# A change to a kernel

A Trainium2 kernel in Tile for eight cores. Each change is traced through the code before it is run; then its result is given, and at the end why.

## The inputs

From the reference program:

~~~python
kernel_name = 'mk_macaron_d1_jaxref_r8_394cdf'
~~~

The reference program's inputs, by name, type and shape, before any split over the cores:

~~~text
L0_attn_x: bfloat16 [8, 512, 256]
L0_attn_Wq: bfloat16 [256, 2048]
L0_attn_bq: bfloat16 [2048]
L0_attn_Wk: bfloat16 [256, 512]
L0_attn_bk: bfloat16 [512]
L0_attn_Wv: bfloat16 [256, 512]
L0_attn_bv: bfloat16 [512]
L0_attn_Wo: bfloat16 [2048, 256]
L0_attn_bo: bfloat16 [256]
L0_ffn_weight: bfloat16 [256, 256]
L0_ffn_bias: bfloat16 [256]
L0_ffn_ln_gamma: bfloat16 [256]
L0_ffn_ln_beta: bfloat16 [256]
~~~

## The kernel

This version passes the check below.

~~~python
import numpy as np
import ml_dtypes
import concourse.bass as bass
from concourse import mybir
from concourse.libnrt import Fabric, PhysicalAddress
from concourse.replica_groups import logical_to_physical_core_id
F32 = mybir.dt.float32
BF16 = mybir.dt.bfloat16
ACT = mybir.ActivationFunctionType
ALU = mybir.AluOpType
AX = mybir.AxisListType
S, E, NQ, NKV, HD = 512, 256, 16, 4, 128
WIN = 64
EPS = 1e-5
ENG = {mybir.EngineType.PE, mybir.EngineType.Activation, mybir.EngineType.DVE}
GROUPS = [list(range(8))]
def input_shard_spec():
    return {"L0_attn_x": (("core_a", "core_b", "hbm"), None, None)}
def _tables():
    half = HD // 2
    freqs = 1.0 / 10000.0 ** (2.0 * np.arange(half, dtype=np.float64) / HD)
    ang = freqs[:, None] * np.arange(S, dtype=np.float64)[None, :]
    cos, sin = np.cos(ang), np.sin(ang)
    c2 = np.repeat(cos, 2, 0)
    s2 = np.repeat(sin, 2, 0)
    s2[1::2] *= -1.0
    kk = np.arange(128)[:, None]
    r = np.arange(64)[None, :]
    band = ((kk >= r) & (kk <= r + WIN)).astype(np.float64)
    first = band * (kk >= 64)
    masks = np.concatenate([first, band, band, band, band], 1)
    ident = np.eye(128)
    swap = np.zeros((128, 128))
    for p in range(128):
        swap[p ^ 1, p] = 1.0
    return np.concatenate([c2, s2, masks, ident, swap], 1).astype(ml_dtypes.bfloat16)
T_COS, T_SIN, T_MASK, T_ID, T_SW, T_N = 0, 512, 1024, 1344, 1472, 1600
def kernel(tc, ins, outs):
    nc = tc.nc
    out = outs[0]
    x_in = ins["L0_attn_x"]
    tabs_d = nc.inline_tensor(_tables(), name="tabs")
    from contextlib import ExitStack
    with ExitStack() as es:
        wp = es.enter_context(tc.sbuf_pool(name="weights", bufs=1))
        ap_ = es.enter_context(tc.sbuf_pool(name="acts", bufs=1))
        rp = es.enter_context(tc.sbuf_pool(name="rot", bufs=3))
        ps = es.enter_context(tc.psum_pool(name="psum", bufs=2))
        nc.scalar.preload_act_table_set("natural_log_exp_and_others")
        x_sb = wp.tile([128, 4, 256], BF16, name="x_sb")
        xr = x_in[0].rearrange("(i p) e -> p i e", p=128)
        fw = wp.tile([128, 2, 256], BF16, name="fw")
        tabs = wp.tile([128, T_N], BF16, name="tabs_sb")
        rows = wp.tile([24, 128], BF16, name="rows")
        bias_bc = wp.tile([128, 256], BF16, name="bias_bc")
        bo_bc = wp.tile([128, 256], BF16, name="bo_bc")
        bv_bc = wp.tile([128, 512], BF16, name="bv_bc")
        wq = wp.tile([128, 2, 2048], BF16, name="wq")
        wk = wp.tile([128, 2, 512], BF16, name="wk")
        wv = wp.tile([128, 2, 512], BF16, name="wv")
        wo = wp.tile([128, 16, 256], BF16, name="wo")
        nc.sync.dma_start(out=fw[:], in_=ins["L0_ffn_weight"].rearrange("(c p) i -> p c i", p=128))
        nc.scalar.dma_start(out=x_sb[:, 0:2, :], in_=xr[:, 0:2, :])
        nc.sync.dma_start(out=tabs[:, T_MASK:T_N], in_=tabs_d[:, T_MASK:T_N])
        nc.scalar.dma_start(out=rows[20:22, :], in_=ins["L0_ffn_ln_gamma"].rearrange("(c p) -> c p", p=128))
        nc.sync.dma_start(out=rows[22:24, :], in_=ins["L0_ffn_ln_beta"].rearrange("(c p) -> c p", p=128))
        nc.sync.dma_start(out=rows[0:16, :], in_=ins["L0_attn_bq"].rearrange("(h d) -> h d", d=128))
        nc.scalar.dma_start(out=rows[16:20, :], in_=ins["L0_attn_bk"].rearrange("(h d) -> h d", d=128))
        nc.sync.dma_start(out=x_sb[:, 2:4, :], in_=xr[:, 2:4, :])
        nc.gpsimd.dma_start(out=bias_bc[:], in_=ins["L0_ffn_bias"][:].partition_broadcast(128))
        nc.sync.dma_start(out=wk[:], in_=ins["L0_attn_Wk"].rearrange("(c p) n -> p c n", p=128))
        nc.sync.dma_start(out=tabs[:, 0:T_MASK], in_=tabs_d[:, 0:T_MASK])
        wq_r = ins["L0_attn_Wq"].rearrange("(c p) n -> p c n", p=128)
        nc.sync.dma_start(out=wq[:, :, 0:512], in_=wq_r[:, :, 0:512])
        nc.sync.dma_start(out=wv[:], in_=ins["L0_attn_Wv"].rearrange("(c p) n -> p c n", p=128))
        nc.gpsimd.dma_start(out=bv_bc[:], in_=ins["L0_attn_bv"][:].partition_broadcast(128))
        nc.gpsimd.dma_start(out=bo_bc[:], in_=ins["L0_attn_bo"][:].partition_broadcast(128))
        for g in range(1, 4):
            nc.sync.dma_start(out=wq[:, :, g * 512:(g + 1) * 512], in_=wq_r[:, :, g * 512:(g + 1) * 512])
        wo_r = ins["L0_attn_Wo"].rearrange("(h p) n -> p h n", p=128)
        for g in range(2):
            nc.sync.dma_start(out=wo[:, g * 8:(g + 1) * 8, :], in_=wo_r[:, g * 8:(g + 1) * 8, :])
        ident = tabs[:, T_ID:T_ID + 128]
        swap = tabs[:, T_SW:T_SW + 128]
        onesf = wp.tile([128, 128], F32, name="onesf")
        nc.vector.memset(onesf[:], 1.0)
        e1 = wp.tile([128, 2], F32, name="e1")
        nc.vector.memset(e1[:, 0:1], EPS * EPS)
        nc.vector.memset(e1[:, 1:2], EPS)
        ones32 = wp.tile([128, 32], BF16, name="ones32")
        nc.vector.memset(ones32[:], 1.0)
        x1 = ap_.tile([128, 4, 256], F32, name="x1")
        x1b = ap_.tile([128, 4, 256], F32, name="x1b")
        x2 = ap_.tile([128, 4, 256], F32, name="x2")
        x2b = ap_.tile([128, 4, 256], F32, name="x2b")
        x3 = ap_.tile([128, 4, 256], BF16, name="x3")
        recv = [ap_.tile([128, 7, 2, 256], BF16, name=f"recv{h}") for h in range(2)]
        xnT = ap_.tile([128, 2, S], BF16, name="xnT")
        krot = ap_.tile([128, NKV, 64 + S], BF16, name="krot")
        ksw = ap_.tile([128, NKV, 64 + S], BF16, name="ksw")
        nc.gpsimd.memset(krot[:, :, 0:64], 0.0)
        nc.gpsimd.memset(ksw[:, :, 0:64], 0.0)
        v_al = ap_.tile([128, 4, 512], BF16, name="v_al")
        v_sh = ap_.tile([128, 4, 512], BF16, name="v_sh")
        nc.gpsimd.memset(v_sh[0:64, 0, :], 0.0)
        stats = ap_.tile([128, 12, 6], F32, name="stats")
        mv = ap_.tile([128, 12, 2], F32, name="mv")
        rstd = ap_.tile([128, 12, 2], F32, name="rstd")
        warm = wp.tile([128, 8], BF16, name="warm")
        nc.gpsimd.partition_broadcast(warm[:], ones32[0:1, 0:8])
        def stat(stage, src, t):
            k = stage * 4 + t
            nc.vector.bn_stats(stats[:, k, :], src[:, t, :])
            nc.vector.bn_aggr(mv[:, k, :], stats[:, k, :])
        def scale(stage, t, double):
            k = stage * 4 + t
            nc.scalar.activation(rstd[:, k, 0:1], mv[:, k, 1:2], ACT.Ln, bias=e1[:, 0:1] if double else e1[:, 1:2], scale=1.0 + EPS if double else 1.0)
            nc.scalar.activation(rstd[:, k, 1:2], rstd[:, k, 0:1], ACT.Exp, scale=-0.5)
        def xhat(stage, src, t):
            k = stage * 4 + t
            xh = rp.tile([128, 256], BF16, name="xh")
            nc.vector.tensor_scalar(out=xh[:], in0=src[:, t, :], scalar1=mv[:, k, 0:1], scalar2=rstd[:, k, 1:2], op0=ALU.subtract, op1=ALU.mult)
            return xh
        def tpose(xh, dst, ptag):
            tp = ps.tile([128, 2, 128], BF16, name="tp", tag=ptag)
            for c in range(2):
                nc.tensor.transpose(tp[:, c, :], xh[:, c * 128:(c + 1) * 128], ident)
            nc.scalar.copy(dst, tp[:])
        asum = wp.tile([128, 2], F32, name="asum")
        junk = wp.tile([128, 256], BF16, name="junk")
        nc.vector.tensor_reduce(out=asum[:, 0:1], in_=fw[:, 0, :], axis=AX.X, op=ALU.add, apply_absolute_value=True)
        nc.scalar.activation(junk[:], fw[:, 1, :], ACT.Abs, accum_out=asum[:, 1:2])
        tot = ps.tile([128, 1], F32, name="tot", tag="o")
        for c in range(2):
            nc.tensor.matmul(tot[:], onesf[:], asum[:, c:c + 1], start=(c == 0), stop=(c == 1))
        wraw_ps = ps.tile([128, 2, 256], BF16, name="wraw_ps", tag="s")
        for ic in range(2):
            for oc in range(2):
                nc.tensor.transpose(wraw_ps[:, ic, oc * 128:(oc + 1) * 128], fw[:, oc, ic * 128:(ic + 1) * 128], ident)
        wraw = wp.tile([128, 2, 256], BF16, name="wraw")
        nc.scalar.copy(wraw[:], wraw_ps[:])
        bT_ps = ps.tile([128, 24], BF16, name="bT_ps", tag="s")
        nc.tensor.transpose(bT_ps[:], rows[:], ident[0:24, 0:24])
        bT = wp.tile([128, 24], F32, name="bT")
        nc.scalar.copy(bT[:], bT_ps[:])
        gbT = wp.tile([128, 4], F32, name="gbT")
        nc.scalar.mul(gbT[:], bT_ps[:, 20:24], -0.5)
        betaB = wp.tile([128, 2, 128], BF16, name="betaB")
        for c in range(2):
            nc.scalar.mul(betaB[:, c, :], onesf[:], gbT[:, 2 + c:3 + c])
        stat(0, x_sb, 0)
        stat(0, x_sb, 1)
        thr = wp.tile([128, 2], F32, name="thr")
        nc.vector.tensor_scalar(out=thr[:, 0:1], in0=tot[:], scalar1=0.5 / 65536.0, scalar2=0.5 * EPS, op0=ALU.mult, op1=ALU.add)
        nc.vector.tensor_scalar(out=thr[:, 1:2], in0=tot[:], scalar1=-0.5 / 65536.0, scalar2=-0.5 * EPS, op0=ALU.mult, op1=ALU.add)
        scale(0, 0, True)
        scale(0, 1, True)
        pos = wp.tile([128, 2, 256], BF16, name="pos")
        nc.vector.tensor_scalar(out=pos[:], in0=wraw[:], scalar1=thr[:, 0:1], scalar2=None, op0=ALU.is_gt)
        nwT = wp.tile([128, 2, 256], BF16, name="nwT")
        nc.vector.scalar_tensor_tensor(out=nwT[:], in0=wraw[:], scalar=thr[:, 1:2], in1=pos[:], op0=ALU.is_lt, op1=ALU.subtract)
        wT = wp.tile([128, 2, 256], BF16, name="wT")
        for c in range(2):
            nc.vector.tensor_scalar_mul(wT[:, c, :], nwT[:, c, :], gbT[:, c:c + 1])
        xhT = ap_.tile([128, 2, S], BF16, name="xhT")
        tpose(xhat(0, x_sb, 0), xhT[:, :, 0:128], "o")
        tpose(xhat(0, x_sb, 1), xhT[:, :, 128:256], "o")
        fb_ps = ps.tile([128, 256], F32, name="fb_ps", tag="q")
        for c in range(2):
            nc.tensor.matmul(fb_ps[:], betaB[:, c, :], nwT[:, c, :], start=(c == 0), stop=(c == 1))
        fb = wp.tile([128, 256], F32, name="fb")
        nc.vector.scalar_tensor_tensor(out=fb[:], in0=bias_bc[:], scalar=0.5, in1=fb_ps[:], op0=ALU.mult, op1=ALU.add)
        def ffn1(t):
            f = ps.tile([128, 256], F32, name="f", tag="s")
            nc.tensor.matmul(f[:], ident, x_sb[:, t, :], start=True, stop=False)
            for c in range(2):
                nc.tensor.matmul(f[:], xhT[:, c, t * 128:(t + 1) * 128], wT[:, c, :], start=False, stop=(c == 1))
            nc.vector.tensor_add(x1[:, t, :], f[:], fb[:])
        for t in range(2):
            ffn1(t)
            stat(1, x1, t)
            scale(1, t, False)
            tpose(xhat(1, x1, t), xnT[:, :, t * 128:(t + 1) * 128], "o")
        stat(0, x_sb, 2)
        stat(0, x_sb, 3)
        scale(0, 2, True)
        scale(0, 3, True)
        cos_t = tabs[:, T_COS:T_COS + S]
        sin_t = tabs[:, T_SIN:T_SIN + S]
        wq_v = wq[:].rearrange("p c (h d) -> p c h d", d=HD)
        wk_v = wk[:].rearrange("p c (h d) -> p c h d", d=HD)
        def proj(w, h0, bcol, dst, tsl):
            for hh in range(2):
                qp = ps.tile([128, 2, 256], F32, name="qp", tag="q")
                for j in range(2):
                    for c in range(2):
                        nc.tensor.matmul(qp[:, j, :], w[:, c, h0 + 2 * hh + j], xnT[:, c, tsl], start=(c == 0), stop=(c == 1))
                for j in range(2):
                    k = 2 * hh + j
                    nc.scalar.activation(dst[:, k, :], qp[:, j, :], ACT.Identity, bias=bT[:, bcol + k:bcol + k + 1])
        def k_proj(hf):
            tsl = slice(hf * 256, hf * 256 + 256)
            kr = rp.tile([128, NKV, 256], BF16, name="qa")
            proj(wk_v, 0, 16, kr, tsl)
            u1 = rp.tile([128, NKV, 256], BF16, name="t1")
            u2 = rp.tile([128, NKV, 256], BF16, name="t2")
            for kh in range(2):
                hs = slice(2 * kh, 2 * kh + 2)
                nc.vector.tensor_mul(u1[:, hs], kr[:, hs], cos_t[:, None, tsl].to_broadcast([128, 2, 256]))
                nc.vector.tensor_mul(u2[:, hs], kr[:, hs], sin_t[:, None, tsl].to_broadcast([128, 2, 256]))
            return u1, u2
        def k_rot(hf, u):
            u1, u2 = u
            t0 = hf * 256
            for kh in range(2):
                hs = slice(2 * kh, 2 * kh + 2)
                kp2 = ps.tile([128, 2, 256], F32, name="kp2", tag="q")
                nc.tensor.matmul(kp2[:], ident, u1[:, hs, :], start=True, stop=False)
                nc.tensor.matmul(kp2[:], swap, u2[:, hs, :], start=False, stop=True)
                nc.scalar.copy(krot[:, hs, 64 + t0:64 + t0 + 256], kp2[:])
                for a in range(2):
                    b = 1 - a
                    nc.sync.dma_start(out=ksw[a::2, hs, 64 + t0:64 + t0 + 256], in_=krot[b::2, hs, 64 + t0:64 + t0 + 256])
        def v_proj(t, ptag):
            vp = ps.tile([128, 512], F32, name="vp", tag=ptag)
            for c in range(2):
                nc.tensor.matmul(vp[:], xnT[:, c, t * 128:(t + 1) * 128], wv[:, c, :], start=(c == 0), stop=(c == 1))
            nc.vector.tensor_add(v_al[:, t, :], vp[:], bv_bc[:])
            nc.sync.dma_start(out=v_sh[64:128, t, :], in_=v_al[0:64, t, :])
            if t < 3:
                nc.sync.dma_start(out=v_sh[0:64, t + 1, :], in_=v_al[64:128, t, :])
        T, PP, R, O = {}, {}, {}, {}
        wacc = {}
        def q_proj(s):
            hf, kv = divmod(s, 4)
            tsl = slice(hf * 256, hf * 256 + 256)
            qa = rp.tile([128, 4, 256], BF16, name="qa")
            proj(wq_v, kv * 4, kv * 4, qa, tsl)
            T[s] = qa, rp.tile([128, 4, 256], BF16, name="t1"), rp.tile([128, 4, 256], BF16, name="t2")
        def q_rot(s, which):
            tsl = slice(s // 4 * 256, s // 4 * 256 + 256)
            tab = sin_t if which else cos_t
            nc.vector.tensor_mul(T[s][1 + which][:], T[s][0][:], tab[:, None, tsl].to_broadcast([128, 4, 256]))
        def scores(s):
            hf, kv = divmod(s, 4)
            t0 = hf * 256
            _, t1, t2 = T.pop(s)
            P = PP[s] = rp.tile([128, 4, 4, 64], BF16, name="P")
            sps = []
            for bh in range(2):
                sp = ps.tile([128, 2, 256], F32, name="sp", tag="s")
                sps.append(sp)
                for j in range(2):
                    b = 2 * bh + j
                    kb = t0 + b * 64
                    nc.tensor.matmul(sp[:, j, :], krot[:, kv, kb:kb + 128], t1[:, :, b * 64:b * 64 + 64], start=True, stop=False)
                    nc.tensor.matmul(sp[:, j, :], ksw[:, kv, kb:kb + 128], t2[:, :, b * 64:b * 64 + 64], start=False, stop=True)
                nc.scalar.activation(P[:, 2 * bh:2 * bh + 2], sp[:].rearrange("p b (h q) -> p b h q", h=4), ACT.Exp, scale=HD ** -0.5)
        def mask(s, bh):
            hf, kv = divmod(s, 4)
            Pv = PP[s][:, 2 * bh:2 * bh + 2]
            m0 = T_MASK + 64 * (2 * bh + (1 if hf else 0))
            mk = tabs[:, m0:m0 + 128].rearrange("p (b q) -> p b q", b=2)[:, :, None, :].to_broadcast([128, 2, 4, 64])
            nc.vector.tensor_mul(Pv, Pv, mk)
        def sums(s):
            P = PP[s]
            sm = ps.tile([128, 256], F32, name="sm", tag="m", bufs=1)
            for b in range(4):
                nc.tensor.matmul(sm[32 * b:32 * b + 32, :], ones32[:], P[:, b], start=True, stop=True, tile_position=(0, 32 * b))
            R4 = rp.tile([128, 256], BF16, name="R4")
            lns = rp.tile([128, 256], F32, name="lns")
            nc.scalar.activation(lns[:], sm[:], ACT.Ln)
            nc.scalar.activation(R4[:], lns[:], ACT.Exp, scale=-1.0)
            Rb = R[s] = rp.tile([128, 4, 256], BF16, name="Rb")
            for b in range(4):
                nc.gpsimd.partition_broadcast(Rb[:, b, :], R4[32 * b:32 * b + 1, :])
        def av(s, bh):
            hf, kv = divmod(s, 4)
            P = PP[s]
            op = ps.tile([128, 2, 256], F32, name="op", tag="o")
            for j in range(2):
                b = 2 * bh + j
                gb_ = hf * 4 + b
                vt = v_al if gb_ % 2 else v_sh
                nc.tensor.matmul(op[:, j, :], vt[:, gb_ // 2, kv * 128:(kv + 1) * 128], P[:, b], start=True, stop=True)
            return op
        def normalize(s, bh, op):
            if bh == 0:
                O[s] = rp.tile([128, 4, 256], BF16, name="OT")
            ov = O[s][:, :, bh * 128:(bh + 1) * 128].rearrange("p h (b q) -> p b h q", b=2)
            nc.vector.tensor_mul(ov, op[:].rearrange("p b (h q) -> p b h q", h=4), R[s][:, 2 * bh:2 * bh + 2, :].rearrange("p b (h q) -> p b h q", h=4))
        def outp(s):
            hf, kv = divmod(s, 4)
            OT = O.pop(s)
            if kv == 0:
                wacc[hf] = ps.tile([128, 2, 256], F32, name="wacc", tag="w", bufs=1)
            w = wacc[hf]
            for j in range(2):
                for h in range(4):
                    nc.tensor.matmul(w[:, j, :], OT[:, h, j * 128:(j + 1) * 128], wo[:, kv * 4 + h, :],
                                     start=(kv == 0 and h == 0 and j == 0), stop=(kv == 3 and h == 3), skip_group_check=True)
        x2T = ap_.tile([128, 2, S], BF16, name="x2T")
        def end_a(hf):
            for j in range(2):
                t = 2 * hf + j
                nc.vector.tensor_add(x2[:, t, :], wacc[hf][:, j, :], x1b[:, t, :])
                stat(2, x2, t)
                scale(2, t, True)
        def end_b(hf):
            for j in range(2):
                t = 2 * hf + j
                tpose(xhat(2, x2, t), x2T[:, :, t * 128:(t + 1) * 128], "q")
                nc.vector.tensor_add(x2b[:, t, :], x2[:, t, :], fb[:])
        def end_c(hf):
            for j in range(2):
                t = 2 * hf + j
                f = ps.tile([128, 256], F32, name="f", tag="q")
                for c in range(2):
                    nc.tensor.matmul(f[:], x2T[:, c, t * 128:(t + 1) * 128], wT[:, c, :], start=(c == 0), stop=(c == 1))
                nc.vector.tensor_add(x3[:, t, :], f[:], x2b[:, t, :])
        def send(cc, hf):
            for arm in tc.SwitchCoreId([mybir.EngineType.Pool], n=128):
                r = arm.logical % 8
                if r == 0:
                    if hf == 0:
                        cc.wait_entry_barrier(synchronizes=[])
                    cc.wait_inc(cc.sems[hf], 3 * 16 + 4 * 8, acquire=[recv[hf][:]])
                    continue
                tgt = PhysicalAddress.from_phys(logical_to_physical_core_id(arm.logical - r))
                pa = arm.pa
                mask_ = Fabric.Trn2.get_dma_mask(pa.rid, int(pa.se_id), tgt.rid, int(tgt.se_id))
                cc.remote_dma(recv[hf][:, r - 1, :, :], x3[:, 2 * hf:2 * hf + 2, :], remote_sem=cc.sems[hf],
                              pid=tgt.pnc, routing_id=tgt.rid, dma_engine_mask=mask_)
        def store(pid, hf):
            with tc.If(pid == 0):
                nc.sync.dma_start(out=out[0, hf * 256:(hf + 1) * 256, :].rearrange("(i p) e -> p i e", p=128), in_=x3[:, 2 * hf:2 * hf + 2, :])
                for i in range(2):
                    tk = hf * 256 + i * 128
                    nc.sync.dma_start(out=out[1:8, tk:tk + 128, :].rearrange("r p e -> p r e"), in_=recv[hf][:, :, i, :])
        u = k_proj(0)
        q_proj(0)
        k_rot(0, u)
        q_rot(0, 0)
        q_rot(0, 1)
        v_proj(0, "o")
        v_proj(1, "o")
        q_proj(1)
        for t in (2, 3):
            tpose(xhat(0, x_sb, t), xhT[:, :, t * 128:(t + 1) * 128], "o")
        for t in (0, 1):
            nc.vector.tensor_add(x1b[:, t, :], x1[:, t, :], bo_bc[:])
        q_rot(1, 0)
        q_rot(1, 1)
        for t in (2, 3):
            ffn1(t)
        for t in (2, 3):
            stat(1, x1, t)
            scale(1, t, False)
        hold = {}
        with tc.collective(replica_groups=GROUPS, shared_outs=[recv[0][:], recv[1][:]], sems=2) as cc:
            for s in range(9):
                ops = []
                if True:
                    if s < 8:
                        scores(s)
                    if s >= 1:
                        ops = [av(s - 1, 0), av(s - 1, 1)]
                    if s == 0:
                        for t in (2, 3):
                            tpose(xhat(1, x1, t), xnT[:, :, t * 128:(t + 1) * 128], "o")
                    if s < 6:
                        q_proj(s + 2)
                    for bh in range(2):
                        if s < 8:
                            mask(s, bh)
                        if s >= 1:
                            normalize(s - 1, bh, ops[bh])
                    if s == 0:
                        hold["u"] = k_proj(1)
                    if s == 1:
                        k_rot(1, hold["u"])
                        for t in (2, 3):
                            v_proj(t, "o")
                    if s == 5:
                        end_b(0)
                    if s < 8:
                        sums(s)
                    if s < 6:
                        q_rot(s + 2, 0)
                        q_rot(s + 2, 1)
                    if s == 2:
                        for t in (2, 3):
                            nc.vector.tensor_add(x1b[:, t, :], x1[:, t, :], bo_bc[:])
                    if s == 5:
                        end_c(0)
                    if s >= 1:
                        outp(s - 1)
                    if s == 4:
                        end_a(0)
                if s == 6:
                    send(cc, 0)
            if True:
                end_a(1)
                end_b(1)
                end_c(1)
            send(cc, 1)
        pid = nc.sync.partition_id()
        store(pid, 0)
        store(pid, 1)
~~~

## The check

Each version is built for the chip and then run in the instruction-level simulator with its race detector on. The run must end, and the outputs must be finite and agree with the reference within bounds. A version can fail by a data race, a semaphore race, a deadlock, NaN or inf, wrong values, a read of memory that it has not written, or a refusal by the build. The simulator fills memory that was never written with NaN and refuses most reads of bytes that still belong to an earlier tile. Tile gives a tile its slot at its first write; tiles of one tag take their slots in the order in which the code first writes them, while other ready work may be reordered; a deadlock over slots is found when the kernel is built.

## Change 1, to the kernel above

~~~diff
--- before.py
+++ after.py
@@ -13,6 +13,7 @@
 WIN = 64
 EPS = 1e-5
 ENG = {mybir.EngineType.PE, mybir.EngineType.Activation, mybir.EngineType.DVE}
+LOW, HIGH = float((127 - 60) << 23), 1.0
 GROUPS = [list(range(8))]
 def input_shard_spec():
     return {"L0_attn_x": (("core_a", "core_b", "hbm"), None, None)}
@@ -33,8 +34,10 @@
     swap = np.zeros((128, 128))
     for p in range(128):
         swap[p ^ 1, p] = 1.0
-    return np.concatenate([c2, s2, masks, ident, swap], 1).astype(ml_dtypes.bfloat16)
-T_COS, T_SIN, T_MASK, T_ID, T_SW, T_N = 0, 512, 1024, 1344, 1472, 1600
+    addm = np.zeros((128, 256))
+    addm[:64] = np.concatenate([np.where(first.T > 0, 0.0, -1e30), np.where(band.T > 0, 0.0, -1e30)], 1)
+    return np.concatenate([c2, s2, masks, ident, swap, addm], 1).astype(ml_dtypes.bfloat16)
+T_COS, T_SIN, T_MASK, T_ID, T_SW, T_ADD, T_N = 0, 512, 1024, 1344, 1472, 1600, 1856
 def kernel(tc, ins, outs):
     nc = tc.nc
     out = outs[0]
@@ -61,7 +64,7 @@
         wo = wp.tile([128, 16, 256], BF16, name="wo")
         nc.sync.dma_start(out=fw[:], in_=ins["L0_ffn_weight"].rearrange("(c p) i -> p c i", p=128))
         nc.scalar.dma_start(out=x_sb[:, 0:2, :], in_=xr[:, 0:2, :])
-        nc.sync.dma_start(out=tabs[:, T_MASK:T_N], in_=tabs_d[:, T_MASK:T_N])
+        nc.sync.dma_start(out=tabs[:, T_MASK:T_ADD], in_=tabs_d[:, T_MASK:T_ADD])
         nc.scalar.dma_start(out=rows[20:22, :], in_=ins["L0_ffn_ln_gamma"].rearrange("(c p) -> c p", p=128))
         nc.sync.dma_start(out=rows[22:24, :], in_=ins["L0_ffn_ln_beta"].rearrange("(c p) -> c p", p=128))
         nc.sync.dma_start(out=rows[0:16, :], in_=ins["L0_attn_bq"].rearrange("(h d) -> h d", d=128))
@@ -74,6 +77,7 @@
         nc.sync.dma_start(out=wq[:, :, 0:512], in_=wq_r[:, :, 0:512])
         nc.sync.dma_start(out=wv[:], in_=ins["L0_attn_Wv"].rearrange("(c p) n -> p c n", p=128))
         nc.gpsimd.dma_start(out=bv_bc[:], in_=ins["L0_attn_bv"][:].partition_broadcast(128))
+        nc.gpsimd.dma_start(out=tabs[:, T_ADD:T_N], in_=tabs_d[:, T_ADD:T_N])
         nc.gpsimd.dma_start(out=bo_bc[:], in_=ins["L0_attn_bo"][:].partition_broadcast(128))
         for g in range(1, 4):
             nc.sync.dma_start(out=wq[:, :, g * 512:(g + 1) * 512], in_=wq_r[:, :, g * 512:(g + 1) * 512])
@@ -106,6 +110,13 @@
         stats = ap_.tile([128, 12, 6], F32, name="stats")
         mv = ap_.tile([128, 12, 2], F32, name="mv")
         rstd = ap_.tile([128, 12, 2], F32, name="rstd")
+        t1h = [ap_.tile([128, NKV, 4, 256], BF16, name=f"t1h{h}") for h in range(2)]
+        t2h = [ap_.tile([128, NKV, 4, 256], BF16, name=f"t2h{h}") for h in range(2)]
+        otf = ap_.tile([128, NQ, 256], BF16, name="otf")
+        chk = ap_.tile([128, 16], F32, name="chk")
+        bad = ap_.tile([128, 8], F32, name="bad")
+        badb = ap_.tile([128, 2], BF16, name="badb")
+        flag = ap_.tile([1, 2], mybir.dt.int32, name="flag")
         warm = wp.tile([128, 8], BF16, name="warm")
         nc.gpsimd.partition_broadcast(warm[:], ones32[0:1, 0:8])
         def stat(stage, src, t):
@@ -236,11 +247,11 @@
             tsl = slice(hf * 256, hf * 256 + 256)
             qa = rp.tile([128, 4, 256], BF16, name="qa")
             proj(wq_v, kv * 4, kv * 4, qa, tsl)
-            T[s] = qa, rp.tile([128, 4, 256], BF16, name="t1"), rp.tile([128, 4, 256], BF16, name="t2")
+            T[s] = qa, t1h[hf][:, kv], t2h[hf][:, kv]
         def q_rot(s, which):
             tsl = slice(s // 4 * 256, s // 4 * 256 + 256)
             tab = sin_t if which else cos_t
-            nc.vector.tensor_mul(T[s][1 + which][:], T[s][0][:], tab[:, None, tsl].to_broadcast([128, 4, 256]))
+            nc.vector.tensor_mul(T[s][1 + which], T[s][0][:], tab[:, None, tsl].to_broadcast([128, 4, 256]))
         def scores(s):
             hf, kv = divmod(s, 4)
             t0 = hf * 256
@@ -268,6 +279,9 @@
             for b in range(4):
                 nc.tensor.matmul(sm[32 * b:32 * b + 32, :], ones32[:], P[:, b], start=True, stop=True, tile_position=(0, 32 * b))
             R4 = rp.tile([128, 256], BF16, name="R4")
+            smi = sm[:].bitcast(mybir.dt.int32)
+            nc.vector.tensor_reduce(out=chk[:, s:s + 1], in_=smi, axis=AX.X, op=ALU.max)
+            nc.vector.tensor_reduce(out=chk[:, 8 + s:9 + s], in_=smi, axis=AX.X, op=ALU.min)
             lns = rp.tile([128, 256], F32, name="lns")
             nc.scalar.activation(lns[:], sm[:], ACT.Ln)
             nc.scalar.activation(R4[:], lns[:], ACT.Exp, scale=-1.0)
@@ -300,10 +314,11 @@
                     nc.tensor.matmul(w[:, j, :], OT[:, h, j * 128:(j + 1) * 128], wo[:, kv * 4 + h, :],
                                      start=(kv == 0 and h == 0 and j == 0), stop=(kv == 3 and h == 3), skip_group_check=True)
         x2T = ap_.tile([128, 2, S], BF16, name="x2T")
-        def end_a(hf):
+        def end_a(hf, w=None):
+            w = wacc[hf] if w is None else w
             for j in range(2):
                 t = 2 * hf + j
-                nc.vector.tensor_add(x2[:, t, :], wacc[hf][:, j, :], x1b[:, t, :])
+                nc.vector.tensor_add(x2[:, t, :], w[:, j, :], x1b[:, t, :])
                 stat(2, x2, t)
                 scale(2, t, True)
         def end_b(hf):
@@ -318,6 +333,52 @@
                 for c in range(2):
                     nc.tensor.matmul(f[:], x2T[:, c, t * 128:(t + 1) * 128], wT[:, c, :], start=(c == 0), stop=(c == 1))
                 nc.vector.tensor_add(x3[:, t, :], f[:], x2b[:, t, :])
+        def flagged(hf):
+            nc.vector.tensor_scalar(out=bad[:, 0:4], in0=chk[:, 4 * hf:4 * hf + 4], scalar1=HIGH, scalar2=None, op0=ALU.is_gt)
+            nc.vector.tensor_scalar(out=bad[:, 4:8], in0=chk[:, 8 + 4 * hf:12 + 4 * hf], scalar1=LOW, scalar2=None, op0=ALU.is_lt)
+            nc.vector.tensor_reduce(out=badb[:, hf:hf + 1], in_=bad[:], axis=AX.X, op=ALU.max)
+            cnt = ps.tile([1, 1], F32, name="cnt", tag="m", bufs=1)
+            nc.tensor.matmul(cnt[:], badb[:, hf:hf + 1], ones32[:, 0:1], start=True, stop=True)
+            nc.vector.tensor_copy(flag[0:1, hf:hf + 1], cnt[:])
+            return nc.values_load(flag[0:1, hf:hf + 1], engines=(mybir.EngineType.PE, mybir.EngineType.Activation, mybir.EngineType.DVE))
+        def redo(hf):
+            t0 = hf * 256
+            for kv in range(NKV):
+                for b in range(4):
+                    kb = t0 + b * 64
+                    gb_ = hf * 4 + b
+                    qs = slice(b * 64, b * 64 + 64)
+                    sp = ps.tile([64, 4, 128], F32, name="spf", tag="s")
+                    for h in range(4):
+                        nc.tensor.matmul(sp[:, h, :], t1h[hf][:, kv, h, qs], krot[:, kv, kb:kb + 128], start=True, stop=False)
+                        nc.tensor.matmul(sp[:, h, :], t2h[hf][:, kv, h, qs], ksw[:, kv, kb:kb + 128], start=False, stop=True)
+                    a0 = T_ADD + (0 if gb_ == 0 else 128)
+                    sf = rp.tile([64, 4, 128], F32, name="sf", bufs=1)
+                    nc.vector.tensor_add(sf[:], sp[:], tabs[0:64, None, a0:a0 + 128].to_broadcast([64, 4, 128]))
+                    mx = rp.tile([64, 4], F32, name="mx", bufs=1)
+                    nc.vector.tensor_reduce(out=mx[:], in_=sf[:], axis=AX.X, op=ALU.max)
+                    nc.vector.tensor_tensor(out=sf[:], in0=sf[:], in1=mx[:, :, None].to_broadcast([64, 4, 128]), op=ALU.subtract)
+                    nc.scalar.activation(sf[:], sf[:], ACT.Exp, scale=HD ** -0.5)
+                    nc.vector.tensor_reduce(out=mx[:], in_=sf[:], axis=AX.X, op=ALU.add)
+                    nc.vector.reciprocal(mx[:], mx[:])
+                    pf = rp.tile([64, 4, 128], BF16, name="pf", bufs=1)
+                    nc.vector.tensor_mul(pf[:], sf[:], mx[:, :, None].to_broadcast([64, 4, 128]))
+                    pt = ps.tile([128, 4, 64], BF16, name="pt", tag="q")
+                    for h in range(4):
+                        nc.tensor.transpose(pt[:, h, :], pf[:, h, :], ident[0:64, 0:64])
+                    pts = rp.tile([128, 4, 64], BF16, name="pts", bufs=1)
+                    nc.scalar.copy(pts[:], pt[:])
+                    op = ps.tile([128, 256], F32, name="opf", tag="o")
+                    vt = v_al if gb_ % 2 else v_sh
+                    nc.tensor.matmul(op[:], vt[:, gb_ // 2, kv * 128:kv * 128 + 128], pts[:], start=True, stop=True)
+                    nc.scalar.copy(otf[:, kv * 4:kv * 4 + 4, qs], op[:].rearrange("p (h q) -> p h q", h=4))
+            w = ps.tile([128, 2, 256], F32, name="waccf", tag="s")
+            for j in range(2):
+                for h in range(NQ):
+                    nc.tensor.matmul(w[:, j, :], otf[:, h, j * 128:(j + 1) * 128], wo[:, h, :], start=(h == 0 and j == 0), stop=(h == NQ - 1), skip_group_check=True)
+            end_a(hf, w)
+            end_b(hf)
+            end_c(hf)
         def send(cc, hf):
             for arm in tc.SwitchCoreId([mybir.EngineType.Pool], n=128):
                 r = arm.logical % 8
@@ -356,7 +417,7 @@
         for t in (2, 3):
             stat(1, x1, t)
             scale(1, t, False)
-        hold = {}
+        hold, fl = {}, {}
         with tc.collective(replica_groups=GROUPS, shared_outs=[recv[0][:], recv[1][:]], sems=2) as cc:
             for s in range(9):
                 ops = []
@@ -397,12 +458,18 @@
                         outp(s - 1)
                     if s == 4:
                         end_a(0)
+                if s == 3 or s == 7:
+                    fl[s // 4] = flagged(s // 4)
                 if s == 6:
+                    with tc.If(fl[0] > 0, preferred_fallthrough_block=False):
+                        redo(0)
                     send(cc, 0)
             if True:
                 end_a(1)
                 end_b(1)
                 end_c(1)
+            with tc.If(fl[1] > 0, preferred_fallthrough_block=False):
+                redo(1)
             send(cc, 1)
         pid = nc.sync.partition_id()
         store(pid, 0)
~~~

### Trace

1. The hunks, in order.
 - `LOW, HIGH`: two Python floats, 67·2^23 = 562036736 and 1.0.
 - `_tables`, `T_ADD = 1600`, `T_N = 1856`: 256 more table columns, with additive masks in rows 0..63.
 - DMAs: the sync load of `tabs` now stops at `T_ADD`; a gpsimd DMA loads 1600..1855.
 - New SBUF: `t1h`, `t2h` (two each), `otf`, `chk`, `bad`, `badb`, `flag`.
 - `q_proj`/`q_rot`: rotated q goes to `t1h`/`t2h` instead of tags `t1`/`t2`.
 - `sums`: two reduces of `sm` read as int32.
 - `end_a`: optional PSUM source.
 - `flagged`: a `cnt` tile on tag "m", a register load for PE, Activation and DVE.
 - `redo`: PSUM tags s, q, o; SBUF tags `sf`, `mx`, `pf`, `pts` with bufs=1.
 - Main loop: `flagged` at s=3 and s=7, `If` plus `redo` at s=6 and after the loop.

2. Table columns. Before the change the concatenation has 512+512+320+128+128 = 1600 columns; `addm` brings it to 1856 = `T_N`. `first.T` is [64,128], and it and `band.T` side by side fill `addm[:64]`. Readers use only `tabs[0:64, None, a0:a0 + 128]` with a0 = 1600 or 1728, so the last column read is 1855. The three DMAs cover 0..1023, 1024..1599 and 1600..1855. Every byte read has a writer.

3. Space per partition. The added tiles are four of 4·4·256·2 = 8 KiB (32 KiB), `otf` 8 KiB, about 0.5 KiB of table, and `sf` 2 KiB, `pf` 1 KiB, `pts` 0.5 KiB. The existing tiles come to roughly 35 KiB of weights, 56 KiB of activations and 42 KiB of rotating tiles. About 175 KiB is far from the roughly 208 KiB usable that the Trainium skill's SBUF page gives. PSUM banks stay at o 2, s 2, q 2, m 1, w 1 = 8. `spf` is 4·128·4 = 2048 B, one bank; `waccf` is 2048 B; `cnt`, `pt` and `opf` are smaller.

4. Rotated q. `T[s] = qa, t1h[hf][:, kv], t2h[hf][:, kv]` gives [128,4,256] views. For s=0, kv=0, hf=0; s=3 writes kv=3; s=7 writes `t1h[1][:, 3]`. `scores` slices `t1[:, :, b * 64:b * 64 + 64]`, legal on that view. `q_rot` drops `[:]` because the items are views already. No two s share a region, so nothing needed later is overwritten, and `redo(hf)` finds all four kv written. The `t1`/`t2` tags remain for `k_proj` only.

5. Detector values. `sm` is fully written by four column tiles before `smi` is read. `chk` columns s and 8+s: s=0 fills 0 and 8, s=3 fills 3 and 11, s=7 fills 7 and 15. `flagged(0)` reads 0:4 and 8:12, `flagged(1)` reads 4:8 and 12:16; all are written by then. A sum is a positive float; near 1 its bits are about 1.07e9. Against `HIGH` = 1.0, `is_gt` is true for any ordinary sum. So `bad` holds a 1 in every row, `badb` is 1, `cnt` = 128, and `flag` = 128. Both `If` bodies therefore run in practice, and the result of `redo` is what the check sees.

6. Does the detector collide in PSUM? DVE reads `sm` while Activation reads it for Ln. Two engines in one bank and quadrant are an error on silicon, by the Trainium skill's PSUM page. Tile serializes any same-bank pair of engines within a tensor, and the view comes from `sm[:]`. `cnt` on tag "m" takes the slot after `sm` of s=3 is released, and `sm` of s=4 waits until `tensor_copy` has read `cnt`. There is no cycle. The reduce into bf16 `badb` is a max of 0/1 values, not an accumulation, so nothing is lost.

7. Scores in `redo`. lhsT is `t1h[hf][:, kv, h, qs]` [128,64], rhs is `krot[:, kv, kb:kb + 128]` [128,128]; the output [64,128] fits `sp[:, h, :]`. For hf=0, b=0: kb=0; for hf=1, b=3: kb=448, ending at 576 = 64+512. Each h has start then stop before the next h starts. The second start clears the bits of the bank, not the data, and the h=0 group is already closed.

8. Softmax. Row r is a query, and `first.T` hides keys below 64 only when `gb_ == 0`, matching the multiplicative table. The additive value is finite; subtracting the row max and Exp with scale 128^-0.5 gives 0 at hidden keys. Each row keeps at least its own key, so the sum is at least 1 and the reciprocal is finite. `mx` is written by max, read by the subtract, then rewritten by the add: Tile tracks those on one tile. `sf` in place has the same elements in and out.

9. Transpose and AV. `pf[:, h, :]` [64,128] with `ident[0:64, 0:64]` gives [128,64] bf16, the input dtype, at an even contiguous run. `pts` as [128,256] meets `vt[:, gb_ // 2, kv*128:...]` [128,128]: the same choice of `v_al`/`v_sh` as `av`. `otf[:, kv*4:kv*4+4, qs]` over kv 0..3 and b 0..3 covers all 16 heads and 256 tokens. The probabilities are already normalized, so no `Rb` is needed.

10. Output projection. `waccf` starts only at h=0, j=0, which clears the bank; j=1, h=0 has clear bits and overwrites. That is the first idiom of the PSUM page. `end_a(hf, w)` then rewrites `x2`, `end_b` rewrites `x2T` and `x2b`, `end_c` rewrites `x3`. None accumulates on its old value: `x2` is built from `w` and `x1b`, with `x1b` already holding the bias.

11. Is the other half harmed? At s=6 `wacc[1]` holds outp(4) and outp(5), partial, on tag "w". `redo(0)` uses banks of s, q, o only, and two live tiles share no bank, so those bits survive. Tiles of s, q and o from s=6 all have their readers written before the `If`: `normalize(5)` reads the `op` tiles and Exp reads `sp`. No slot is held across the `If` by a reader placed after it.

12. Engines in the branch. Everything in `redo` is on PE, Activation and DVE; tensor, scalar and vector calls only, with no DMA or gpsimd. The register load names exactly these three. `send` on Pool reads `x3` after the `If`, a dependency Tile must carry out of the branch. The value comes from a copy to `flag` three steps earlier, and each half has its own column. How the builder treats a register live over the loop is not printed; nothing printed contradicts it.

13. Weighing. Changing `HIGH` to 1.0 makes the recomputation certain, yet it yields the same attention in fp32 softmax, so values should stay within bounds. The riskiest new access is the conditional rewrite of `x3` before `send`; it is closed by `send(cc, 0)` standing after the `If`, under Tile's tracking. The remaining risk is a builder rule about `If` inside the collective or the int32 view. The forecast is a pass.

Verdict before the run: it passes the check (chance of passing: 75 in 100).

### Result

The version passed the check.

## Why change 1 passed

A near version deadlocked:

~~~text
concourse.bass_interp.DeadlockException: Deadlock detected!
Tile waccf_1039 (needed by I-910, BassTileConditionalBlock from kernel.py::463) is waiting for a slot of tag 'w' of pool 'psum' (bufs=1); all of that tag's slots are held by wacc_853.
If the tiles on a line above must be live at the same time, raise bufs= for their tag or give some of them another tag.
Core 0, ins I-1104, BassTileSwitchBlock from kernel.py::382 deadlocked waiting for instruction I-1099, InstTensorTensor from kernel.py::335 to complete in instruction I-1104
[cut]
~~~

From that version to this one (the hunks that bear on the fault; 8 others are left out):

~~~diff
--- before.py
+++ after.py
@@ -370,7 +371,7 @@
                     op = ps.tile([128, 256], F32, name="opf", tag="o")
                     vt = v_al if gb_ % 2 else v_sh
-                    nc.tensor.matmul(op[:], vt[:, gb_ // 2, bass.ds(kv * 128, 128)], pts[:], start=True, stop=True)
-                    nc.scalar.copy(otf[:, bass.ds(kv * 4, 4), qs], op[:].rearrange("p (h q) -> p h q", h=4))
-            w = ps.tile([128, 2, 256], F32, name="waccf", tag="w", bufs=1)
+                    nc.tensor.matmul(op[:], vt[:, gb_ // 2, kv * 128:kv * 128 + 128], pts[:], start=True, stop=True)
+                    nc.scalar.copy(otf[:, kv * 4:kv * 4 + 4, qs], op[:].rearrange("p (h q) -> p h q", h=4))
+            w = ps.tile([128, 2, 256], F32, name="waccf", tag="s")
             for j in range(2):
                 for h in range(NQ):
~~~

The change could most easily have broken at the PSUM slot of `waccf` inside `redo(0)`. The line that keeps it right is `w = ps.tile([128, 2, 256], F32, name="waccf", tag="s")`.

At s=5 `outp(4)` has kv == 0 and takes the only slot of tag "w" (`bufs=1`) for `wacc[1]`. That tile is still accumulating at s=6. Its last matmuls come with `outp(7)` at s=8, and its readers are in `end_a(1)` after the loop. The `If` at s=6 stands before all of them.

The near version gave `waccf` `tag="w", bufs=1`. Its message says `waccf_1039`, needed by a `BassTileConditionalBlock`, waits for a slot of tag 'w' held by `wacc_853`. Likely these are the `fl[0]` block and `wacc[1]`. The send's switch block then waits on an `InstTensorTensor`, likely the `x3` add of `end_c`.

The rule comes from the message: tiles of one tag live together need separate slots. Tag "s" has two slots. The `sp` tiles of s=6 are read by the Exp in `scores(6)`, written before the `If`, and each `spf` by its own `tensor_add`, so both slots come free.

`HIGH` = 1.0 lies below the int32 bits of any ordinary positive sum, so by the code both `redo` calls run and their values were checked.

On a chip. No chip run of this version is shown, and a pass in the simulator leaves that open.

The trace in hindsight. The forecast was right. Step 11 decided it: `wacc[1]` partial on tag "w", and "`redo(0)` uses banks of s, q, o only", with no reader of those tags placed after the `If`. Its last sentence, "No slot is held across the `If` by a reader placed after it", is false beyond those tags: `wacc[1]` holds the only slot of "w" until `end_a(1)`, and the `P` tile of s=6 is still to be read by `av(6)` at s=7.

Step 12 is false in "a copy to `flag` three steps earlier": that holds for half 0 (s=3 to s=6). Half 1 is flagged at s=7 and tested after s=8.

Step 13 named the rewrite of `x3` as the riskiest access; the near run puts the risk at the `waccf` slot, which step 11 had closed. Step 13 also speaks of changing `HIGH` to 1.0, but the kernel above has no `HIGH`: the change adds it.

The pass settles for build and simulator the doubts left open: the `If` inside the collective, the register from `values_load`, and the int32 view of `sm`. Steps 12 and 13 left those to unprinted builder rules.

To carry over. When a conditional recomputation allocates a PSUM tile, check which tile holds each slot of its tag at that point. If an accumulator of that tag has its last reader written after the block, and that reader cannot be reordered before the block, the new tile needs another tag or another slot, or the block has to stand after that reader.
